# A change to a kernel

A Trainium2 kernel in raw Bass. Each change is traced through the code before it is run; then its result is given, and at the end why.

## The inputs

From the reference program:

~~~python
kernel_name = 'mk_dlrm_tower_d1_rec_r8_6a1820'
~~~

The reference program's inputs, by name, type and shape:

~~~text
dense_ctx: float32 [512, 16]
ids: int32 [512, 32]
tbl_0: float32 [125000, 32]
tbl_1: float32 [12500, 32]
tbl_2: float32 [125000, 32]
tbl_3: float32 [12500, 32]
tbl_4: float32 [125000, 32]
tbl_5: float32 [1000, 32]
tbl_6: float32 [1000, 32]
tbl_7: float32 [12500, 32]
tbl_8: float32 [1250, 32]
tbl_9: float32 [125000, 32]
tbl_10: float32 [1250, 32]
tbl_11: float32 [1250, 32]
tbl_12: float32 [1250, 32]
tbl_13: float32 [1000, 32]
tbl_14: float32 [125000, 32]
tbl_15: float32 [1250, 32]
tbl_16: float32 [125000, 32]
tbl_17: float32 [125000, 32]
tbl_18: float32 [1250, 32]
tbl_19: float32 [12500, 32]
tbl_20: float32 [1000, 32]
tbl_21: float32 [1250, 32]
tbl_22: float32 [1250, 32]
tbl_23: float32 [12500, 32]
tbl_24: float32 [12500, 32]
tbl_25: float32 [1250, 32]
tbl_26: float32 [1000, 32]
tbl_27: float32 [1000, 32]
tbl_28: float32 [12500, 32]
tbl_29: float32 [1000, 32]
tbl_30: float32 [1250, 32]
tbl_31: float32 [1000, 32]
W_top1: float32 [272, 512]
b_top1: float32 [512]
W_top2: float32 [512, 256]
b_top2: float32 [256]
W_top3: float32 [256, 1]
L0_rec_filter_0: float32 [1, 1024, 128]
L0_rec_filter_1: float32 [1, 4096, 128]
~~~

## The kernel

This version passes the check below.

~~~python
from contextlib import ExitStack
import concourse.bass as bass
from concourse import mybir
FIELDS, DIM, BATCH = 32, 32, 512
MAPS = 128
QUARTERS = 128 // FIELDS
ROWS = BATCH // QUARTERS
TILES = 4
CHUNKS = ROWS // TILES
COLS = TILES * 128
RUN = TILES * DIM
SHIFTS = 4
GROUPS = 4
SPLIT = 2
WHOLE = GROUPS - SPLIT
BANK = 512
V_SUMS = [(slice(0, FIELDS), slice(1, GROUPS)), (slice(FIELDS, 2 * FIELDS), slice(0, GROUPS)),
          (slice(2 * FIELDS, 4 * FIELDS), slice(0, GROUPS))]
HEADS = BANK // MAPS
BANKS = FIELDS // HEADS
HALF = BANKS // 2
FEEDS = HALF * HEADS
DRING, ARING = 4, 2
SEL_WIDE = 2 * 128 - QUARTERS
CTX, TOP1, TOP2 = 16, 512, 256
T1, T2 = TOP1 // 128, TOP2 // 128
W_PIECES = BANKS
W_EARLY = 5
W_PIECE = FIELDS * MAPS // W_PIECES
FOLDS = [(slice(2, 9), slice(9, 16)), (slice(2, 5), slice(5, 8)), (slice(2, 4), slice(4, 9, 4))]
WARM_UPS = 14
LEAD = 3
def dlrm_tower(nc, table, ids, dense, w0a, w0b, w0c, w1, wt1, bt1, wt2, bt2, wt3, select, identity, out):
    fp32, f32r, i32 = mybir.dt.float32, mybir.dt.float32r, mybir.dt.int32
    ALU = mybir.AluOpType
    ACT = mybir.ActivationFunctionType
    AX = mybir.AxisListType
    with ExitStack() as ctx:
        def sb(name, shape, dt=fp32):
            return ctx.enter_context(nc.sbuf_tensor(name, shape, dt))
        def sem(name):
            return ctx.enter_context(nc.semaphore(name))
        x_rows = nc.dram_tensor("x_rows", (2, 2 * FIELDS, COLS), fp32, kind="Internal").ap()
        raw_ids = sb("raw_ids", [128, ROWS + 1], i32)
        all_ids = sb("all_ids", [128, ROWS], i32)
        row_ids = [sb(f"row_ids{p}", [128, TILES], i32) for p in range(2)]
        emb = [sb(f"emb{p}", [128, RUN]) for p in range(2)]
        weigh = [sb(f"weigh{p}", [128, TILES, FIELDS]) for p in range(2)]
        x_same = [sb(f"x_same{p}", [128, COLS]) for p in range(2)]
        x_shift = [sb(f"x_shift{p}", [128, GROUPS, COLS]) for p in range(2)]
        x_last = [sb(f"x_last{p}", [3 * FIELDS, COLS]) for p in range(2)]
        z = [sb(f"z{p}", [128, GROUPS, COLS]) for p in range(2)]
        z_last = [sb(f"z_last{p}", [3 * FIELDS, COLS]) for p in range(2)]
        z_hi = sb("z_hi", [128, SPLIT, COLS], f32r)
        z_lo = sb("z_lo", [128, SPLIT, COLS], f32r)
        z_parts = [sb(f"z_parts{p}", [3 * FIELDS, COLS], f32r) for p in range(2)]
        v = sb("v", [128, GROUPS, MAPS])
        v_b = sb("v_b", [128, GROUPS, MAPS])
        v_last = sb("v_last", [3 * FIELDS, MAPS])
        v_hi = sb("v_hi", [128, SPLIT, MAPS], f32r)
        v_lo = sb("v_lo", [128, SPLIT, MAPS], f32r)
        v_parts = sb("v_parts", [3 * FIELDS, MAPS], f32r)
        cur1 = [sb(f"cur1_{p}", [128, COLS]) for p in range(2)]
        cur_hi = [sb(f"cur_hi{p}", [128, COLS], f32r) for p in range(2)]
        cur_lo = [sb(f"cur_lo{p}", [128, COLS], f32r) for p in range(2)]
        w_raw = sb("w_raw", [128, FIELDS * MAPS])
        w_hi = sb("w_hi", [128, FIELDS * MAPS], f32r)
        w_lo = sb("w_lo", [128, FIELDS * MAPS], f32r)
        part = [sb(f"part{p}", [128, TILES, 2, MAPS]) for p in range(2)]
        prod = [sb(f"prod{i}", [128, FEEDS, MAPS]) for i in range(TILES)]
        side = [sb(f"side{p}", [128, TILES, MAPS]) for p in range(2)]
        both = sb("both", [128, TILES, MAPS])
        whole = sb("whole", [128, TILES, MAPS])
        cur2_hi = [sb(f"cur2_hi{p}", [128, TILES, MAPS], f32r) for p in range(2)]
        cur2_lo = [sb(f"cur2_lo{p}", [128, TILES, MAPS], f32r) for p in range(2)]
        sel_wide = sb("sel_wide", [128, SEL_WIDE])
        sel = [sb(f"sel{p}", [128, 128], f32r) for p in range(2)]
        ident = sb("ident", [128, 128])
        pool1 = sb("pool1", [128, TILES, CHUNKS * QUARTERS])
        pool2_rows = sb("pool2_rows", [128, TILES, MAPS])
        pool2 = sb("pool2", [128, BATCH])
        ctx_sb = sb("ctx_sb", [CTX, BATCH])
        wt1_sb = sb("wt1_sb", [128, 2, TOP1])
        wt1_ctx = sb("wt1_ctx", [CTX, TOP1])
        bt1_sb = sb("bt1_sb", [128, T1])
        wt2_sb = sb("wt2_sb", [128, T1, TOP2])
        bt2_sb = sb("bt2_sb", [128, T2])
        wt3_sb = sb("wt3_sb", [128, T2])
        h1 = w_raw[:, 0:T1 * BATCH].rearrange("n (f b) -> n f b", f=T1)
        h2 = w_raw[:, T1 * BATCH:(T1 + T2) * BATCH].rearrange("n (f b) -> n f b", f=T2)
        y_sb = sb("y_sb", [1, BATCH])
        def ps(name):
            return ctx.enter_context(nc.psum_tensor(name, [128, BANK], fp32))
        t_dve = [ps(f"t_dve{r}") for r in range(DRING)]
        t_act = [ps(f"t_act{r}") for r in range(ARING)]
        acc1 = ps("acc1")
        acc_pool2 = ps("acc_pool2")
        ids_loaded, v_loaded, sel_loaded, top_loaded = (
            sem("ids_loaded"), sem("v_loaded"), sem("sel_loaded"), sem("top_loaded"))
        w_loaded = [sem(f"w_loaded{k}") for k in range(W_PIECES)]
        gathered = [sem(f"gathered{p}") for p in range(2)]
        rows_written = [sem(f"rows_written{p}") for p in range(2)]
        x_first = [sem(f"x_first{p}") for p in range(2)]
        x_rest = [sem(f"x_rest{p}") for p in range(2)]
        out_written = sem("out_written")
        ids_ready = sem("ids_ready")
        row_ids_ready = sem("row_ids_ready")
        v_ready, wh_ready, wl_ready = sem("v_ready"), sem("wh_ready"), sem("wl_ready")
        weigh_ready = sem("weigh_ready")
        z_ready = sem("z_ready")
        z_rounded = sem("z_rounded")
        pair_rounded = sem("pair_rounded")
        z_parts_ready = sem("z_parts_ready")
        z_lo_ready = sem("z_lo_ready")
        layer1_done = sem("layer1_done")
        hi_ready, cur1_ready = sem("hi_ready"), sem("cur1_ready")
        lo_ready = sem("lo_ready")
        pool1_ready = sem("pool1_ready")
        dve_bank, act_bank = sem("dve_bank"), sem("act_bank")
        added = sem("added")
        weighed = sem("weighed")
        folded = sem("folded")
        side_ready = sem("side_ready")
        summed = sem("summed")
        sel_ready = sem("sel_ready")
        cur2_hi_ready = sem("cur2_hi_ready")
        cur2_ready = sem("cur2_ready")
        pool2_done = sem("pool2_done")
        pool2_rows_ready, pool2_turned, pool2_ready = sem("pool2_rows_ready"), sem("pool2_turned"), sem("pool2_ready")
        top1_done, top2_done, top3_done = sem("top1_done"), sem("top2_done"), sem("top3_done")
        h1_ready, h2_ready, y_ready = sem("h1_ready"), sem("h2_ready"), sem("y_ready")
        block = ctx.enter_context(nc.Block())
        def wait(eng, s, value):
            if not (isinstance(value, int) and value <= 0):
                eng.wait_ge(s, value)
        def over_chunks(eng, chunk, head=2, tail=2, after_head=None):
            for c in range(head):
                chunk(c, c % 2)
            if after_head is not None:
                after_head()
            with eng.Fori(head // 2, (CHUNKS - tail) // 2) as pair:
                for parity in range(2):
                    chunk(pair * 2 + parity, parity)
            for c in range(CHUNKS - tail, CHUNKS):
                chunk(c, c % 2)
        def before(c, parity):
            return (c - parity) // 2
        @block.sync
        def _(sp):
            sp.dma_start(raw_ids[:, :], ids).then_inc(ids_loaded, 16)
            def chunk(c, p):
                turn = before(c, p) + 1
                wait(sp, layer1_done, c - 1)
                sp.wait_ge(gathered[p], turn * (16 * TILES))
                rows = x_rows[p].rearrange("h (q c) -> q h c", q=QUARTERS)
                sp.dma_start(rows[:, 0:FIELDS], emb[p][:, :]).then_inc(rows_written[p], 16)
                sp.dma_start(rows[:, FIELDS:2 * FIELDS], emb[p][:, :]).then_inc(rows_written[p], 16)
                sp.wait_ge(rows_written[p], turn * (16 * 2))
                src = x_rows[p]
                first, stride = src.offset, COLS
                sp.dma_start(x_same[p][:, :],
                             bass.AP(src.tensor, first, [[0, SHIFTS], [stride, FIELDS], [1, COLS]])).then_inc(x_first[p], 16)
                def shifted(first_group, groups):
                    return bass.AP(src.tensor, first + first_group * stride,
                                   [[GROUPS * stride, SHIFTS], [stride, FIELDS], [1, groups * COLS]])
                sp.dma_start(x_shift[p][:, 0:WHOLE, :].rearrange("p g c -> p (g c)"),
                             shifted(0, WHOLE)).then_inc(x_first[p], 16)
                sp.dma_start(x_last[p][:, :],
                             bass.AP(src.tensor, first + FIELDS // 2 * stride,
                                     [[0, 3], [stride, FIELDS], [1, COLS]])).then_inc(x_rest[p], 16)
                sp.dma_start(x_shift[p][:, WHOLE:GROUPS, :].rearrange("p g c -> p (g c)"),
                             shifted(WHOLE, SPLIT)).then_inc(x_rest[p], 16)
            def top_loads():
                sp.dma_start(ctx_sb[:, :], dense).then_inc(top_loaded, 16)
                sp.dma_start(ident[:, :], identity).then_inc(top_loaded, 16)
                sp.dma_start(wt1_sb[:, :, :], wt1[0:256, :].rearrange("(k p) n -> p k n", p=128)).then_inc(top_loaded, 16)
                sp.dma_start(wt1_ctx[:, :], wt1[256:256 + CTX, :]).then_inc(top_loaded, 16)
                sp.dma_start(bt1_sb[:, :], bt1).then_inc(top_loaded, 16)
                sp.dma_start(wt2_sb[:, :, :], wt2.rearrange("(k p) n -> p k n", p=128)).then_inc(top_loaded, 16)
                sp.dma_start(bt2_sb[:, :], bt2).then_inc(top_loaded, 16)
                sp.dma_start(wt3_sb[:, :], wt3).then_inc(top_loaded, 16)
            over_chunks(sp, chunk, after_head=top_loads)
            sp.wait_ge(y_ready, 1)
            sp.dma_start(out, y_sb[:, :]).then_inc(out_written, 16)
            sp.wait_ge(out_written, 16)
        @block.gpsimd
        def _(pool):
            def stage(c, p):
                wait(pool, rows_written[p], before(c, p) * (16 * 2))
                wait(pool, weigh_ready, c - 1)
                nc.gpsimd.tensor_copy(row_ids[p][:, :], all_ids[:, bass.ds(c * TILES, TILES)]).then_inc(row_ids_ready, 1)
            def gather(p, which):
                for i in which:
                    nc.gpsimd.indirect_dma_start(
                        emb[p][:, i * DIM:(i + 1) * DIM], None, table,
                        bass.IndirectOffsetOnAxis(ap=row_ids[p][:, i:i + 1], axis=0)).then_inc(gathered[p], 16)
            def lower_last(c, p):
                low = slice(0, FIELDS)
                pool.wait_ge(z_rounded, c + 1)
                nc.gpsimd.tensor_tensor(z_parts[p][low, :], z_last[p][low, :], z_parts[p][low, :].bitcast(fp32),
                                        ALU.subtract).then_inc(z_parts_ready, 1)
            def lower_pair(c, p):
                pool.wait_ge(pair_rounded, c)
                pool.wait_ge(layer1_done, c)
                nc.gpsimd.tensor_tensor(z_lo[:, 0, :], z[p][:, WHOLE, :], z_hi[:, 0, :].bitcast(fp32),
                                        ALU.subtract).then_inc(z_parts_ready, 1)
            def fold(c, i, p, staged=None):
                src = prod[i]
                tile = c * TILES + i
                pool.wait_ge(weighed, (tile + 1) * HALF)
                for step, (dst, other) in enumerate(FOLDS):
                    if step > 0:
                        pool.wait_ge(folded, tile * len(FOLDS) + step)
                    nc.gpsimd.tensor_tensor(src[:, dst, :], src[:, dst, :], src[:, other, :], ALU.add).then_inc(folded, 1)
                pool.wait_ge(folded, (tile + 1) * len(FOLDS))
                if i == 0:
                    wait(pool, summed, (c - 1) * 2)
                if staged is not None:
                    pool.wait_ge(row_ids_ready, staged + 1)
                nc.gpsimd.tensor_tensor(side[p][:, i, :], src[:, 2, :], src[:, 3, :], ALU.add).then_inc(side_ready, 1)
            pool.wait_ge(ids_ready, 1)
            for c in range(LEAD):
                stage(c, c % 2)
                pool.wait_ge(row_ids_ready, c + 1)
                gather(c % 2, range(TILES))
            lower_last(0, 0)
            lower_last(1, 1)
            def chunk(c, p):
                ahead = not (isinstance(c, int) and c + LEAD >= CHUNKS)
                if not (isinstance(c, int) and c + 1 >= CHUNKS):
                    lower_pair(c + 1, 1 - p)
                for i in range(TILES):
                    if ahead and i == 0:
                        stage(c + LEAD, (p + LEAD) % 2)
                    fold(c, i, p, staged=c + LEAD if ahead and i == 0 else None)
                    if ahead:
                        gather((p + LEAD) % 2, ((0,), (1,), (2, 3), ())[i])
                if not (isinstance(c, int) and c + 2 >= CHUNKS):
                    lower_last(c + 2, p)
            over_chunks(pool, chunk, tail=4)
        @block.scalar
        def _(act):
            act.dma_start(v[:, :, :], w0a).then_inc(v_loaded, 16)
            act.dma_start(v_b[:, :, :], w0b).then_inc(v_loaded, 16)
            act.dma_start(v_last[:, :], bass.AP(w0c.tensor, w0c.offset, [[0, 3], [MAPS, FIELDS], [1, MAPS]])
                          ).then_inc(v_loaded, 16)
            act.dma_start(sel_wide[:, :], select).then_inc(sel_loaded, 16)
            def load_w(k):
                w = slice(k * W_PIECE, (k + 1) * W_PIECE)
                act.dma_start(w_raw[:, w], w1[:, w]).then_inc(w_loaded[k], 16)
            def upper_w(k):
                w = slice(k * W_PIECE, (k + 1) * W_PIECE)
                act.wait_ge(w_loaded[k], 16)
                nc.scalar.activation(w_hi[:, w], w_raw[:, w], ACT.Copy).then_inc(wh_ready, 1)
            def relu1(c, p):
                act.wait_ge(layer1_done, c + 1)
                wait(act, act_bank, (c - 1) * (TILES * HALF))
                nc.scalar.activation(cur_hi[p][:, :].rearrange("m (i q d) -> m i q d", i=TILES, q=QUARTERS),
                                     acc1[:, :].rearrange("m (q i d) -> m i q d", i=TILES, q=QUARTERS),
                                     ACT.Relu).then_inc(hi_ready, 1)
                wait(act, pool1_ready, c - 1)
                nc.scalar.activation(cur1[p][:, :], acc1[:, :], ACT.Relu).then_inc(cur1_ready, 1)
            def round_last(c, p):
                act.wait_ge(z_ready, c * 3 + 2)
                wait(act, layer1_done, c - 1)
                nc.scalar.activation(z_parts[p][:, :], z_last[p][:, :], ACT.Copy).then_inc(z_rounded, 1)
            def round_pair(c, p):
                act.wait_ge(z_ready, c * 3 + 3)
                act.wait_ge(layer1_done, c)
                nc.scalar.activation(z_hi[:, :, :], z[p][:, WHOLE:GROUPS, :], ACT.Copy).then_inc(pair_rounded, 1)
            def relu2(c, p):
                act.wait_ge(summed, c * 2 + 2)
                wait(act, pool2_done, c - 1)
                nc.scalar.activation(cur2_hi[p][:, :, :], whole[:, :, :], ACT.Relu).then_inc(cur2_hi_ready, 1)
            def weigh_tile(c, i, p):
                tile = c * TILES + i
                wait(act, side_ready, tile - TILES + 1)
                wait(act, added, (tile - TILES) * FEEDS + 2)
                if i == 0:
                    act.wait_ge(weigh_ready, c + 1)
                for k in range(HALF):
                    act.wait_ge(act_bank, tile * HALF + k + 1)
                    for j in range(HEADS):
                        h = HEADS * 2 * k + j
                        last = nc.scalar.activation(prod[i][:, HEADS * k + j, :],
                                                    t_act[k % ARING][:, j * MAPS:(j + 1) * MAPS], ACT.Copy,
                                                    scale=weigh[p][:, i, h:h + 1])
                    last.then_inc(weighed, 1)
            def chunk(c, p):
                for i in range(TILES):
                    weigh_tile(c, i, p)
                    if i == 0 and isinstance(c, int) and c == 0:
                        round_last(1, 1)
                    if i == 0 and not (isinstance(c, int) and c + 1 >= CHUNKS):
                        round_pair(c + 1, 1 - p)
                    if i == 1 and not (isinstance(c, int) and c == 0):
                        relu2(c - 1, 1 - p)
                    if i == 1 and not (isinstance(c, int) and c + 1 >= CHUNKS):
                        relu1(c + 1, 1 - p)
                    if i == 2 and not (isinstance(c, int) and c + 2 >= CHUNKS):
                        round_last(c + 2, p)
            for k in range(W_EARLY):
                load_w(k)
            for k in range(W_EARLY):
                upper_w(k)
            act.wait_ge(x_rest[0], 16 * 2)
            for k in range(W_EARLY, W_PIECES):
                load_w(k)
            round_last(0, 0)
            upper_w(W_EARLY)
            relu1(0, 0)
            for k in range(W_EARLY + 1, W_PIECES):
                upper_w(k)
            over_chunks(act, chunk)
            relu2(CHUNKS - 1, (CHUNKS - 1) % 2)
            act.wait_ge(top_loaded, 16 * 8)
            for f in range(T1):
                act.wait_ge(top1_done, f + 1)
                nc.scalar.activation(h1[:, f, :], t_dve[f][:, :], ACT.Relu, bias=bt1_sb[:, f:f + 1]).then_inc(h1_ready, 1)
            for f in range(T2):
                act.wait_ge(top2_done, f + 1)
                nc.scalar.activation(h2[:, f, :], t_act[f][:, :], ACT.Relu, bias=bt2_sb[:, f:f + 1]).then_inc(h2_ready, 1)
            act.wait_ge(top3_done, 1)
            nc.scalar.activation(y_sb[:, :], acc1[0:1, :], ACT.Copy).then_inc(y_ready, 1)
        @block.vector
        def _(dve):
            dve.wait_ge(ids_loaded, 16)
            nc.vector.tensor_tensor(all_ids[:, :], raw_ids[:, 0:ROWS], raw_ids[:, ROWS:ROWS + 1].to_broadcast([128, ROWS]),
                                    ALU.add).then_inc(ids_ready, 1)
            def transpose(c, p):
                dve.wait_ge(gathered[p], (before(c, p) + 1) * (16 * TILES))
                wait(dve, weighed, (c - 1) * (TILES * HALF))
                wait(dve, added, (c - 1) * (TILES * FEEDS))
                nc.vector.transpose(weigh[p][:, :, :].rearrange("p i h -> p (i h)"), emb[p][:, :]).then_inc(weigh_ready, 1)
            def products(c, p, which):
                turn = before(c, p) + 1
                if which == 0:
                    dve.wait_ge(x_first[p], turn * (16 * 2))
                    wait(dve, layer1_done, c - 1)
                elif which == 2:
                    dve.wait_ge(x_rest[p], turn * (16 * 2))
                if which < 2:
                    g = slice(which * 2, which * 2 + 2)
                    nc.vector.tensor_tensor(z[p][:, g, :], x_shift[p][:, g, :],
                                            x_same[p][:, None, :].to_broadcast([128, 2, COLS]),
                                            ALU.mult).then_inc(z_ready, 1)
                else:
                    nc.vector.tensor_tensor(z_last[p][:, :], x_last[p][:, :], x_same[p][0:3 * FIELDS, :],
                                            ALU.mult).then_inc(z_ready, 1)
            def lower_pair(c, p):
                dve.wait_ge(pair_rounded, c)
                dve.wait_ge(layer1_done, c)
                nc.vector.tensor_tensor(z_lo[:, 1, :], z[p][:, WHOLE + 1, :], z_hi[:, 1, :].bitcast(fp32),
                                        ALU.subtract).then_inc(z_lo_ready, 1)
            def lower(c, p):
                dve.wait_ge(cur1_ready, c + 1)
                wait(dve, act_bank, (c - 1) * (TILES * HALF))
                nc.vector.tensor_tensor(
                    cur_lo[p][:, :].rearrange("m (i q d) -> m i q d", i=TILES, q=QUARTERS),
                    cur1[p][:, :].rearrange("m (q i d) -> m i q d", i=TILES, q=QUARTERS),
                    cur_hi[p][:, :].bitcast(fp32).rearrange("m (i q d) -> m i q d", i=TILES, q=QUARTERS),
                    ALU.subtract).then_inc(lo_ready, 1)
            def pooling1(c, p):
                dst = pool1[:, :, bass.ds(c * QUARTERS, QUARTERS)]
                nc.vector.tensor_reduce(dst.rearrange("m i q -> m q i"),
                                        cur1[p][:, :].rearrange("m (q i d) -> m q i d", i=TILES, q=QUARTERS),
                                        AX.X, ALU.add).then_inc(pool1_ready, 1)
            def add_tile(c, i, p):
                tile = c * TILES + i
                if i == 0:
                    wait(dve, summed, (c - 1) * 2)
                    dve.wait_ge(weigh_ready, c + 1)
                for k in range(HALF):
                    dve.wait_ge(dve_bank, tile * HALF + k + 1)
                    for j in range(HEADS):
                        h, step = HEADS * (2 * k + 1) + j, HEADS * k + j
                        src = t_dve[k % DRING][:, j * MAPS:(j + 1) * MAPS]
                        dst = part[p][:, i, step % 2, :]
                        w = weigh[p][:, i, h:h + 1]
                        if step < 2:
                            if step == 0:
                                dve.wait_ge(weighed, tile * HALF + 1)
                            nc.vector.scalar_tensor_tensor(dst, src, w, prod[i][:, step, :],
                                                           ALU.mult, ALU.add).then_inc(added, 1)
                        else:
                            dve.wait_ge(added, tile * FEEDS + step - 1)
                            nc.vector.scalar_tensor_tensor(dst, src, w, dst, ALU.mult, ALU.add).then_inc(added, 1)
            def finish(c, p):
                dve.wait_ge(added, (c + 1) * (TILES * FEEDS))
                nc.vector.tensor_tensor(both[:, :, :], part[p][:, :, 0, :], part[p][:, :, 1, :], ALU.add).then_inc(summed, 1)
                dve.wait_ge(side_ready, (c + 1) * TILES)
                dve.wait_ge(summed, c * 2 + 1)
                wait(dve, cur2_hi_ready, c)
                nc.vector.tensor_tensor(whole[:, :, :], both[:, :, :], side[p][:, :, :], ALU.add).then_inc(summed, 1)
            def lower2(c, p):
                dve.wait_ge(summed, c * 2 + 2)
                dve.wait_ge(cur2_hi_ready, c + 1)
                wait(dve, pool2_done, c - 1)
                nc.vector.scalar_tensor_tensor(cur2_lo[p][:, :, :], whole[:, :, :], 0.0,
                                               cur2_hi[p][:, :, :].bitcast(fp32), ALU.max,
                                               ALU.subtract).then_inc(cur2_ready, 1)
            def place(c, p):
                wait(dve, pool2_done, c - 1)
                nc.vector.tensor_copy(sel[p][:, :], sel_wide[:, bass.ds(c * -QUARTERS + (CHUNKS - 1) * QUARTERS, 128)]
                                      ).then_inc(sel_ready, 1)
            dve.wait_ge(v_loaded, 48)
            for rows, groups in V_SUMS:
                nc.vector.tensor_tensor(v[rows, groups, :], v[rows, groups, :], v_b[rows, groups, :],
                                        ALU.add).then_inc(v_ready, 1)
            nc.vector.tensor_copy(v_parts[:, :], v_last[:, :]).then_inc(v_ready, 1)
            low = slice(2 * FIELDS, 3 * FIELDS)
            dve.wait_ge(v_ready, len(V_SUMS) + 1)
            nc.vector.tensor_tensor(v_parts[low, :], v_last[low, :], v_parts[low, :].bitcast(fp32),
                                    ALU.subtract).then_inc(v_ready, 1)
            nc.vector.tensor_copy(v_hi[:, :, :], v[:, WHOLE:GROUPS, :]).then_inc(v_ready, 1)
            dve.wait_ge(v_ready, len(V_SUMS) + 3)
            nc.vector.tensor_tensor(v_lo[:, :, :], v[:, WHOLE:GROUPS, :], v_hi[:, :, :].bitcast(fp32),
                                    ALU.subtract).then_inc(v_ready, 1)
            dve.wait_ge(sel_loaded, 16)
            transpose(0, 0)
            def lower_w(k):
                w = slice(k * W_PIECE, (k + 1) * W_PIECE)
                dve.wait_ge(wh_ready, k + 1)
                nc.vector.tensor_tensor(w_lo[:, w], w_raw[:, w], w_hi[:, w].bitcast(fp32), ALU.subtract).then_inc(wl_ready, 1)
            for k in range(W_EARLY):
                lower_w(k)
            for which in (0, 2, 1):
                products(0, 0, which)
            lower_w(W_EARLY)
            lower(0, 0)
            for k in range(W_EARLY + 1, W_PIECES):
                lower_w(k)
            pooling1(0, 0)
            for which in (0, 2, 1):
                products(1, 1, which)
            def chunk(c, p):
                fixed = isinstance(c, int)
                more1, more2 = not (fixed and c + 1 >= CHUNKS), not (fixed and c + 2 >= CHUNKS)
                if more1:
                    transpose(c + 1, 1 - p)
                add_tile(c, 0, p)
                if more1:
                    lower_pair(c + 1, 1 - p)
                if not (fixed and c == 0):
                    finish(c - 1, 1 - p)
                add_tile(c, 1, p)
                if not (fixed and c == 0):
                    lower2(c - 1, 1 - p)
                if more2:
                    products(c + 2, p, 0)
                    products(c + 2, p, 2)
                add_tile(c, 2, p)
                if more1:
                    lower(c + 1, 1 - p)
                    pooling1(c + 1, 1 - p)
                place(c, p)
                add_tile(c, 3, p)
                if more2:
                    products(c + 2, p, 1)
            over_chunks(dve, chunk)
            finish(CHUNKS - 1, (CHUNKS - 1) % 2)
            lower2(CHUNKS - 1, (CHUNKS - 1) % 2)
            dve.wait_ge(pool2_done, CHUNKS)
            nc.vector.tensor_copy(pool2_rows[:, :, :].rearrange("p i n -> p (i n)"), acc_pool2[:, :]).then_inc(pool2_rows_ready, 1)
            dve.wait_ge(pool2_turned, 1)
            nc.vector.tensor_copy(pool2[:, :], t_act[0][:, :]).then_inc(pool2_ready, 1)
        @block.tensor
        def _(pe):
            def layer1(c, p, groups):
                if groups[0] == 0:
                    wait(pe, lo_ready, c)
                    wait(pe, cur1_ready, c)
                for g in groups:
                    if g < WHOLE or (g < GROUPS and isinstance(c, int) and c == 0):
                        if g == 0:
                            pe.wait_ge(z_ready, c * 3 + 1)
                        elif g == WHOLE:
                            pe.wait_ge(z_ready, 3)
                        nc.tensor.matmul(acc1[:, :], v[:, g, :], z[p][:, g, :], start=g == 0, stop=False)
                    elif g < GROUPS:
                        k = g - WHOLE
                        if k == 0:
                            pe.wait_ge(z_parts_ready, c * 2 + 1)
                        else:
                            pe.wait_ge(z_lo_ready, c)
                        nc.tensor.matmul(acc1[:, :], v_hi[:, k, :], z_hi[:, k, :], start=False, stop=False)
                        nc.tensor.matmul(acc1[:, :], v_lo[:, k, :], z_hi[:, k, :], start=False, stop=False)
                        nc.tensor.matmul(acc1[:, :], v_hi[:, k, :], z_lo[:, k, :], start=False, stop=False)
                    else:
                        pe.wait_ge(z_parts_ready, c * 2 + 1)
                        nc.tensor.matmul(acc1[:, :], v_parts[:, :], z_parts[p][:, :], start=False,
                                         stop=True).then_inc(layer1_done, 1)
            def layer2(c, i, p):
                tile = c * TILES + i
                cols = slice(i * 128, (i + 1) * 128)
                if i == 0:
                    pe.wait_ge(hi_ready, c + 1)
                    pe.wait_ge(lo_ready, c + 1)
                for k in range(BANKS):
                    if isinstance(c, int) and c == 0 and i == 0:
                        pe.wait_ge(wl_ready, k + 1)
                    n = tile * HALF + k // 2
                    if k % 2 == 1:
                        bank, done = t_dve[(k // 2) % DRING], dve_bank
                        wait(pe, added, (n - DRING + 1) * HEADS)
                    else:
                        bank, done = t_act[(k // 2) % ARING], act_bank
                        wait(pe, weighed, n - ARING + 1)
                    w = slice(k * BANK, (k + 1) * BANK)
                    nc.tensor.matmul(bank[:, :], cur_hi[p][:, cols], w_hi[:, w], start=True, stop=False)
                    nc.tensor.matmul(bank[:, :], cur_hi[p][:, cols], w_lo[:, w], start=False, stop=False)
                    nc.tensor.matmul(bank[:, :], cur_lo[p][:, cols], w_hi[:, w], start=False, stop=True).then_inc(done, 1)
            def pooling(c, p):
                pe.wait_ge(cur2_ready, c + 1)
                pe.wait_ge(sel_ready, c + 1)
                first, last = isinstance(c, int) and c == 0, isinstance(c, int) and c == CHUNKS - 1
                nc.tensor.matmul(acc_pool2[:, :], sel[p][:, :], cur2_hi[p][:, :, :].rearrange("p i n -> p (i n)"),
                                 start=first, stop=False)
                nc.tensor.matmul(acc_pool2[:, :], sel[p][:, :], cur2_lo[p][:, :, :].rearrange("p i n -> p (i n)"),
                                 start=False, stop=last).then_inc(pool2_done, 1)
            pe.wait_ge(wh_ready, HEADS)
            pe.wait_ge(rows_written[0], 16 * 2)
            for _ in range(WARM_UPS):
                nc.tensor.matmul(acc1[:, :], w_hi[:, 0:128], w_hi[:, 0:BANK], start=True, stop=True)
            pe.wait_ge(v_ready, len(V_SUMS) + 4)
            layer1(0, 0, range(GROUPS + 1))
            def chunk(c, p):
                fixed = isinstance(c, int)
                more = not (fixed and c + 1 >= CHUNKS)
                layer2(c, 0, p)
                if more:
                    layer1(c + 1, 1 - p, range(0, 2))
                layer2(c, 1, p)
                if more:
                    layer1(c + 1, 1 - p, range(2, GROUPS + 1))
                layer2(c, 2, p)
                if not (fixed and c == 0):
                    pooling(c - 1, 1 - p)
                layer2(c, 3, p)
            over_chunks(pe, chunk)
            pe.wait_ge(top_loaded, 16 * 8)
            pe.wait_ge(pool1_ready, CHUNKS)
            for f in range(T1):
                pe.wait_ge(added, (CHUNKS * TILES * HALF - DRING + f + 1) * HEADS)
                rows = slice(f * 128, (f + 1) * 128)
                nc.tensor.matmul(t_dve[f][:, :], wt1_ctx[:, rows], ctx_sb[:, :], start=True, stop=False)
                nc.tensor.matmul(t_dve[f][:, :], wt1_sb[:, 0, rows], pool1[:, :, :].rearrange("n i x -> n (i x)"),
                                 start=False, stop=False)
            pooling(CHUNKS - 1, (CHUNKS - 1) % 2)
            pe.wait_ge(weighed, CHUNKS * TILES * HALF)
            pe.wait_ge(pool2_rows_ready, 1)
            for i in range(TILES):
                last = nc.tensor.transpose(t_act[0][:, i * 128:(i + 1) * 128], pool2_rows[:, i, :], ident[:, :])
            last.then_inc(pool2_turned, 1)
            pe.wait_ge(pool2_ready, 1)
            for f in range(T1):
                nc.tensor.matmul(t_dve[f][:, :], wt1_sb[:, 1, f * 128:(f + 1) * 128], pool2[:, :], start=False,
                                 stop=True).then_inc(top1_done, 1)
            for k in range(T1):
                pe.wait_ge(h1_ready, k + 1)
                for f in range(T2):
                    last = nc.tensor.matmul(t_act[f][:, :], wt2_sb[:, k, f * 128:(f + 1) * 128], h1[:, k, :],
                                            start=k == 0, stop=k == T1 - 1)
                    if k == T1 - 1:
                        last.then_inc(top2_done, 1)
            for k in range(T2):
                pe.wait_ge(h2_ready, k + 1)
                last = nc.tensor.matmul(acc1[0:1, :], wt3_sb[:, k:k + 1], h2[:, k, :], start=k == 0, stop=k == T2 - 1)
            last.then_inc(top3_done, 1)
def kernel(**inputs):
    import numpy as np
    import concourse.bacc as bacc
    from concourse import mybir
    from concourse.bass_utils import run_bass_kernel_spmd
    def host(name):
        return np.asarray(inputs[name])
    tables = [host(f"tbl_{f}") for f in range(FIELDS)]
    starts = np.concatenate([[0], np.cumsum([t.shape[0] for t in tables])[:-1]]).astype(np.int32)
    shift, field = np.arange(SHIFTS * GROUPS)[:, None], np.arange(FIELDS)[None, :]
    w0 = host("L0_rec_filter_0").reshape(FIELDS, FIELDS, MAPS)
    def by_group(a):
        return a.reshape(SHIFTS, GROUPS, FIELDS, MAPS).transpose(0, 2, 1, 3).reshape(128, GROUPS, MAPS)
    arrays = {
        "table": np.concatenate(tables),
        "ids": np.concatenate([host("ids").reshape(QUARTERS, ROWS, FIELDS).transpose(0, 2, 1).reshape(128, ROWS),
                               np.tile(starts, QUARTERS)[:, None]], axis=1),
        "dense": host("dense_ctx").reshape(QUARTERS, CHUNKS, TILES, CTX).transpose(3, 2, 1, 0).reshape(CTX, BATCH),
        "w0a": by_group(w0[field, (field + shift) % FIELDS]),
        "w0b": by_group(w0[(field + shift) % FIELDS, field]),
        "w0c": w0[np.arange(FIELDS), (np.arange(FIELDS) + FIELDS // 2) % FIELDS],
        "w1": host("L0_rec_filter_1").reshape(FIELDS, MAPS, MAPS).transpose(1, 0, 2).reshape(MAPS, FIELDS * MAPS),
        "wt1": host("W_top1"),
        "bt1": host("b_top1").reshape(T1, 128).T,
        "wt2": host("W_top2"),
        "bt2": host("b_top2").reshape(T2, 128).T,
        "wt3": host("W_top3").reshape(T2, 128).T,
        "select": np.pad(np.repeat(np.eye(QUARTERS, dtype=np.float32), DIM, axis=0),
                         ((0, 0), (128 - QUARTERS, 128 - QUARTERS))),
        "identity": np.eye(128, dtype=np.float32),
    }
    nc = bacc.Bacc("TRN2", target_bir_lowering=False, num_devices=1)
    given, args = {}, []
    for name, a in arrays.items():
        a = np.ascontiguousarray(a)
        given[f"{name}_dram"] = a
        args.append(nc.dram_tensor(f"{name}_dram", a.shape, mybir.dt.from_np(a.dtype), kind="ExternalInput").ap())
    args.append(nc.dram_tensor("y_dram", (1, BATCH), mybir.dt.float32, kind="ExternalOutput").ap())
    dlrm_tower(nc, *args)
    result = run_bass_kernel_spmd(nc, [given], core_ids=[0])
    y = result.results[0]["y_dram"]
    return y.reshape(TILES, CHUNKS, QUARTERS).transpose(2, 1, 0).reshape(BATCH, 1)
~~~

## The check

Each version is built for the chip and then run in the instruction-level simulator with its race detector on. The run must end, and the outputs must be finite and agree with the reference within bounds. A version can fail by a data race, a semaphore race, a deadlock, NaN or inf, wrong values, a read of memory that it has not written, or a refusal by the build. The simulator fills memory that was never written with NaN and refuses most reads of bytes that still belong to an earlier tile. The race detector takes semaphore waits and drains, with what follows from them, as order. Queue order serves between TensorE's matmuls and transposes, except in the row-tile case below; on another engine it does not order a compute instruction's write after an earlier compute instruction's read, whatever the distance. It also counts as data races, when nothing orders them, two engines on one PSUM bank and 32-partition quadrant, reads included; two matmuls from different row tiles of one tiling mode into one bank and quadrant; and two Pool instructions in which different Q7 cores both read or both write the same 16 partitions, the cores being counted from each operand's start partition. A wait on an engine's compute instruction covers its earlier compute instructions. Most reads of SBUF or PSUM bytes last written under another tensor's name are refused, padding included.

## Change 1, to the kernel above

~~~diff
--- before.py
+++ after.py
@@ -69,7 +69,6 @@
         part = [sb(f"part{p}", [128, TILES, 2, MAPS]) for p in range(2)]
         prod = [sb(f"prod{i}", [128, FEEDS, MAPS]) for i in range(TILES)]
         side = [sb(f"side{p}", [128, TILES, MAPS]) for p in range(2)]
-        both = sb("both", [128, TILES, MAPS])
         whole = sb("whole", [128, TILES, MAPS])
         cur2_hi = [sb(f"cur2_hi{p}", [128, TILES, MAPS], f32r) for p in range(2)]
         cur2_lo = [sb(f"cur2_lo{p}", [128, TILES, MAPS], f32r) for p in range(2)]
@@ -77,17 +76,21 @@
         sel = [sb(f"sel{p}", [128, 128], f32r) for p in range(2)]
         ident = sb("ident", [128, 128])
         pool1 = sb("pool1", [128, TILES, CHUNKS * QUARTERS])
-        pool2_rows = sb("pool2_rows", [128, TILES, MAPS])
-        pool2 = sb("pool2", [128, BATCH])
         ctx_sb = sb("ctx_sb", [CTX, BATCH])
-        wt1_sb = sb("wt1_sb", [128, 2, TOP1])
         wt1_ctx = sb("wt1_ctx", [CTX, TOP1])
         bt1_sb = sb("bt1_sb", [128, T1])
-        wt2_sb = sb("wt2_sb", [128, T1, TOP2])
         bt2_sb = sb("bt2_sb", [128, T2])
         wt3_sb = sb("wt3_sb", [128, T2])
-        h1 = w_raw[:, 0:T1 * BATCH].rearrange("n (f b) -> n f b", f=T1)
-        h2 = w_raw[:, T1 * BATCH:(T1 + T2) * BATCH].rearrange("n (f b) -> n f b", f=T2)
+        wt1_hi, wt1_lo = sb("wt1_hi", [128, 2, TOP1], f32r), sb("wt1_lo", [128, 2, TOP1], f32r)
+        wt2_hi, wt2_lo = sb("wt2_hi", [128, T1, TOP2], f32r), sb("wt2_lo", [128, T1, TOP2], f32r)
+        wt1_raw = w_raw[:, 0:2 * TOP1].rearrange("p (k n) -> p k n", k=2)
+        wt2_raw = w_raw[:, 2 * TOP1:2 * TOP1 + T1 * TOP2].rearrange("p (k n) -> p k n", k=T1)
+        h2 = w_raw[:, 2 * TOP1 + T1 * TOP2:2 * TOP1 + T1 * TOP2 + T2 * BATCH].rearrange("n (f b) -> n f b", f=T2)
+        pool1_hi, pool1_lo = z_hi[:, 0, :], z_lo[:, 0, :]
+        pool2_rows = x_same[0].rearrange("x (i n) -> x i n", i=TILES)
+        h1 = z[0]
+        h1_hi, h1_lo = (w[:, 0:T1 * BATCH].rearrange("n (f b) -> n f b", f=T1) for w in (w_hi, w_lo))
+        pool2_hi, pool2_lo = (w[:, T1 * BATCH:(T1 + 1) * BATCH] for w in (w_hi, w_lo))
         y_sb = sb("y_sb", [1, BATCH])
         def ps(name):
             return ctx.enter_context(nc.psum_tensor(name, [128, BANK], fp32))
@@ -126,9 +129,15 @@
         cur2_hi_ready = sem("cur2_hi_ready")
         cur2_ready = sem("cur2_ready")
         pool2_done = sem("pool2_done")
-        pool2_rows_ready, pool2_turned, pool2_ready = sem("pool2_rows_ready"), sem("pool2_turned"), sem("pool2_ready")
+        pool2_rows_ready = sem("pool2_rows_ready")
+        pool2_turned = sem("pool2_turned")
+        pool2_hi_ready, pool2_lo_ready = sem("pool2_hi_ready"), sem("pool2_lo_ready")
+        top_parts_ready = sem("top_parts_ready")
+        last_side_ready = sem("last_side_ready")
+        h1_hi_ready = sem("h1_hi_ready")
+        h1_steps = sem("h1_steps")
         top1_done, top2_done, top3_done = sem("top1_done"), sem("top2_done"), sem("top3_done")
-        h1_ready, h2_ready, y_ready = sem("h1_ready"), sem("h2_ready"), sem("y_ready")
+        h2_ready, y_ready = sem("h2_ready"), sem("y_ready")
         block = ctx.enter_context(nc.Block())
         def wait(eng, s, value):
             if not (isinstance(value, int) and value <= 0):
@@ -171,12 +180,13 @@
                 sp.dma_start(x_shift[p][:, WHOLE:GROUPS, :].rearrange("p g c -> p (g c)"),
                              shifted(WHOLE, SPLIT)).then_inc(x_rest[p], 16)
             def top_loads():
+                sp.wait_ge(wl_ready, W_PIECES)
                 sp.dma_start(ctx_sb[:, :], dense).then_inc(top_loaded, 16)
                 sp.dma_start(ident[:, :], identity).then_inc(top_loaded, 16)
-                sp.dma_start(wt1_sb[:, :, :], wt1[0:256, :].rearrange("(k p) n -> p k n", p=128)).then_inc(top_loaded, 16)
+                sp.dma_start(wt1_raw, wt1[0:256, :].rearrange("(k p) n -> p k n", p=128)).then_inc(top_loaded, 16)
                 sp.dma_start(wt1_ctx[:, :], wt1[256:256 + CTX, :]).then_inc(top_loaded, 16)
                 sp.dma_start(bt1_sb[:, :], bt1).then_inc(top_loaded, 16)
-                sp.dma_start(wt2_sb[:, :, :], wt2.rearrange("(k p) n -> p k n", p=128)).then_inc(top_loaded, 16)
+                sp.dma_start(wt2_raw, wt2.rearrange("(k p) n -> p k n", p=128)).then_inc(top_loaded, 16)
                 sp.dma_start(bt2_sb[:, :], bt2).then_inc(top_loaded, 16)
                 sp.dma_start(wt3_sb[:, :], wt3).then_inc(top_loaded, 16)
             over_chunks(sp, chunk, after_head=top_loads)
@@ -218,6 +228,10 @@
                 if staged is not None:
                     pool.wait_ge(row_ids_ready, staged + 1)
                 nc.gpsimd.tensor_tensor(side[p][:, i, :], src[:, 2, :], src[:, 3, :], ALU.add).then_inc(side_ready, 1)
+            def split_top(raw, hi, lo, done):
+                nc.gpsimd.tensor_copy(hi, raw).then_inc(top_parts_ready, 1)
+                pool.wait_ge(top_parts_ready, done + 1)
+                nc.gpsimd.tensor_tensor(lo, raw, hi.bitcast(fp32), ALU.subtract).then_inc(top_parts_ready, 1)
             pool.wait_ge(ids_ready, 1)
             for c in range(LEAD):
                 stage(c, c % 2)
@@ -229,7 +243,18 @@
                 ahead = not (isinstance(c, int) and c + LEAD >= CHUNKS)
                 if not (isinstance(c, int) and c + 1 >= CHUNKS):
                     lower_pair(c + 1, 1 - p)
+                if isinstance(c, int) and c == CHUNKS - LEAD:
+                    pool.wait_ge(top_loaded, 16 * 8)
+                    split_top(wt1_raw, wt1_hi[:, :, :], wt1_lo[:, :, :], 0)
+                if isinstance(c, int) and c == CHUNKS - 2:
+                    split_top(wt2_raw, wt2_hi[:, :, :], wt2_lo[:, :, :], 2)
+                if isinstance(c, int) and c == CHUNKS - 1:
+                    pool.wait_ge(layer1_done, CHUNKS)
+                    pool.wait_ge(pool1_ready, CHUNKS)
+                    split_top(pool1[:, :, :].rearrange("n i x -> n (i x)"), pool1_hi, pool1_lo, 4)
                 for i in range(TILES):
+                    if isinstance(c, int) and c * TILES + i == CHUNKS * TILES - 1:
+                        continue
                     if ahead and i == 0:
                         stage(c + LEAD, (p + LEAD) % 2)
                     fold(c, i, p, staged=c + LEAD if ahead and i == 0 else None)
@@ -313,10 +338,12 @@
                 upper_w(k)
             over_chunks(act, chunk)
             relu2(CHUNKS - 1, (CHUNKS - 1) % 2)
+            act.wait_ge(pool2_turned, 1)
+            nc.scalar.activation(pool2_hi, t_act[0][:, :], ACT.Copy).then_inc(pool2_hi_ready, 1)
             act.wait_ge(top_loaded, 16 * 8)
             for f in range(T1):
                 act.wait_ge(top1_done, f + 1)
-                nc.scalar.activation(h1[:, f, :], t_dve[f][:, :], ACT.Relu, bias=bt1_sb[:, f:f + 1]).then_inc(h1_ready, 1)
+                nc.scalar.activation(h1_hi[:, f, :], t_dve[f][:, :], ACT.Relu, bias=bt1_sb[:, f:f + 1]).then_inc(h1_hi_ready, 1)
             for f in range(T2):
                 act.wait_ge(top2_done, f + 1)
                 nc.scalar.activation(h2[:, f, :], t_act[f][:, :], ACT.Relu, bias=bt2_sb[:, f:f + 1]).then_inc(h2_ready, 1)
@@ -385,13 +412,23 @@
                         else:
                             dve.wait_ge(added, tile * FEEDS + step - 1)
                             nc.vector.scalar_tensor_tensor(dst, src, w, dst, ALU.mult, ALU.add).then_inc(added, 1)
+            def last_side(p):
+                dve.wait_ge(weighed, CHUNKS * TILES * HALF)
+                nc.vector.tensor_reduce(side[p][:, TILES - 1, :], prod[TILES - 1][:, 2:FEEDS, :].rearrange("x h n -> x n h"),
+                                        AX.X, ALU.add).then_inc(last_side_ready, 1)
             def finish(c, p):
                 dve.wait_ge(added, (c + 1) * (TILES * FEEDS))
-                nc.vector.tensor_tensor(both[:, :, :], part[p][:, :, 0, :], part[p][:, :, 1, :], ALU.add).then_inc(summed, 1)
-                dve.wait_ge(side_ready, (c + 1) * TILES)
+                wait(dve, cur2_hi_ready, c)
+                wait(dve, cur2_ready, c)
+                nc.vector.tensor_tensor(whole[:, :, :], part[p][:, :, 0, :], part[p][:, :, 1, :], ALU.add).then_inc(summed, 1)
+                if isinstance(c, int) and c == CHUNKS - 1:
+                    dve.wait_ge(side_ready, CHUNKS * TILES - 1)
+                    last_side(p)
+                    dve.wait_ge(last_side_ready, 1)
+                else:
+                    dve.wait_ge(side_ready, (c + 1) * TILES)
                 dve.wait_ge(summed, c * 2 + 1)
-                wait(dve, cur2_hi_ready, c)
-                nc.vector.tensor_tensor(whole[:, :, :], both[:, :, :], side[p][:, :, :], ALU.add).then_inc(summed, 1)
+                nc.vector.tensor_tensor(whole[:, :, :], whole[:, :, :], side[p][:, :, :], ALU.add).then_inc(summed, 1)
             def lower2(c, p):
                 dve.wait_ge(summed, c * 2 + 2)
                 dve.wait_ge(cur2_hi_ready, c + 1)
@@ -461,9 +498,18 @@
             finish(CHUNKS - 1, (CHUNKS - 1) % 2)
             lower2(CHUNKS - 1, (CHUNKS - 1) % 2)
             dve.wait_ge(pool2_done, CHUNKS)
-            nc.vector.tensor_copy(pool2_rows[:, :, :].rearrange("p i n -> p (i n)"), acc_pool2[:, :]).then_inc(pool2_rows_ready, 1)
+            nc.vector.tensor_copy(pool2_rows.rearrange("x i n -> x (i n)"), acc_pool2[:, :]).then_inc(pool2_rows_ready, 1)
             dve.wait_ge(pool2_turned, 1)
-            nc.vector.tensor_copy(pool2[:, :], t_act[0][:, :]).then_inc(pool2_ready, 1)
+            dve.wait_ge(pool2_hi_ready, 1)
+            nc.vector.tensor_tensor(pool2_lo, t_act[0][:, :], pool2_hi.bitcast(fp32), ALU.subtract).then_inc(pool2_lo_ready, 1)
+            dve.wait_ge(top_loaded, 16 * 8)
+            for f in range(T1):
+                dve.wait_ge(h1_hi_ready, f + 1)
+                nc.vector.tensor_scalar(h1[:, f, :], t_dve[f][:, :], bt1_sb[:, f:f + 1], 0.0, ALU.add, ALU.max
+                                        ).then_inc(h1_steps, 1)
+                dve.wait_ge(h1_steps, 2 * f + 1)
+                nc.vector.tensor_tensor(h1_lo[:, f, :], h1[:, f, :], h1_hi[:, f, :].bitcast(fp32), ALU.subtract
+                                        ).then_inc(h1_steps, 1)
         @block.tensor
         def _(pe):
             def layer1(c, p, groups):
@@ -539,28 +585,37 @@
                 layer2(c, 3, p)
             over_chunks(pe, chunk)
             pe.wait_ge(top_loaded, 16 * 8)
-            pe.wait_ge(pool1_ready, CHUNKS)
+            pe.wait_ge(top_parts_ready, 2 * 3)
             for f in range(T1):
                 pe.wait_ge(added, (CHUNKS * TILES * HALF - DRING + f + 1) * HEADS)
                 rows = slice(f * 128, (f + 1) * 128)
                 nc.tensor.matmul(t_dve[f][:, :], wt1_ctx[:, rows], ctx_sb[:, :], start=True, stop=False)
-                nc.tensor.matmul(t_dve[f][:, :], wt1_sb[:, 0, rows], pool1[:, :, :].rearrange("n i x -> n (i x)"),
-                                 start=False, stop=False)
+                for w, x in ((wt1_hi, pool1_hi), (wt1_lo, pool1_hi), (wt1_hi, pool1_lo)):
+                    nc.tensor.matmul(t_dve[f][:, :], w[:, 0, rows], x, start=False, stop=False)
             pooling(CHUNKS - 1, (CHUNKS - 1) % 2)
             pe.wait_ge(weighed, CHUNKS * TILES * HALF)
             pe.wait_ge(pool2_rows_ready, 1)
             for i in range(TILES):
                 last = nc.tensor.transpose(t_act[0][:, i * 128:(i + 1) * 128], pool2_rows[:, i, :], ident[:, :])
             last.then_inc(pool2_turned, 1)
-            pe.wait_ge(pool2_ready, 1)
+            pe.wait_ge(pool2_hi_ready, 1)
             for f in range(T1):
-                nc.tensor.matmul(t_dve[f][:, :], wt1_sb[:, 1, f * 128:(f + 1) * 128], pool2[:, :], start=False,
+                for w in (wt1_hi, wt1_lo):
+                    nc.tensor.matmul(t_dve[f][:, :], w[:, 1, f * 128:(f + 1) * 128], pool2_hi, start=False, stop=False)
+            pe.wait_ge(pool2_lo_ready, 1)
+            for f in range(T1):
+                nc.tensor.matmul(t_dve[f][:, :], wt1_hi[:, 1, f * 128:(f + 1) * 128], pool2_lo, start=False,
                                  stop=True).then_inc(top1_done, 1)
             for k in range(T1):
-                pe.wait_ge(h1_ready, k + 1)
+                pe.wait_ge(h1_hi_ready, k + 1)
                 for f in range(T2):
-                    last = nc.tensor.matmul(t_act[f][:, :], wt2_sb[:, k, f * 128:(f + 1) * 128], h1[:, k, :],
-                                            start=k == 0, stop=k == T1 - 1)
+                    for w in (wt2_hi, wt2_lo):
+                        nc.tensor.matmul(t_act[f][:, :], w[:, k, f * 128:(f + 1) * 128], h1_hi[:, k, :],
+                                         start=k == 0 and w is wt2_hi, stop=False)
+                pe.wait_ge(h1_steps, 2 * k + 2)
+                for f in range(T2):
+                    last = nc.tensor.matmul(t_act[f][:, :], wt2_hi[:, k, f * 128:(f + 1) * 128], h1_lo[:, k, :],
+                                            start=False, stop=k == T1 - 1)
                     if k == T1 - 1:
                         last.then_inc(top2_done, 1)
             for k in range(T2):
~~~

### Trace

1. The diff, hunk by hunk.
- Buffers: `both`, `pool2_rows`, `pool2`, `wt1_sb` and `wt2_sb` go. f32r `wt1_hi/lo` and `wt2_hi/lo` come. Views are set on `w_raw` (`wt1_raw`, `wt2_raw`, `h2`), `z_hi`/`z_lo` (`pool1_hi/lo`), `x_same[0]` (`pool2_rows`), `z[0]` (`h1`) and `w_hi`/`w_lo` (`h1_hi/lo`, `pool2_hi/lo`).
- Semaphores: `pool2_ready` and `h1_ready` go; `pool2_hi_ready`, `pool2_lo_ready`, `top_parts_ready`, `last_side_ready`, `h1_hi_ready`, `h1_steps` come.
- SP: `top_loads` waits `wl_ready` 8; two DMAs land in `w_raw`.
- Pool: three `split_top` calls; the fold of tile 127 is skipped.
- ACT: writes `pool2_hi`, then `h1_hi`.
- DVE: `last_side`, in-place `whole`, `pool2_lo`, `h1`, `h1_lo`.
- PE: the top matmuls on `wt1_sb` and `wt2_sb` become f32r triples.

2. Space, bytes per partition. Through `v_parts`: 67,620. The three `cur` pairs: 12,288, giving 79,908. `w_raw/hi/lo`: 49,152, giving 129,060. `part` 8,192, `prod` 32,768, `side` 4,096, `whole` 2,048, `cur2` 8,192: 184,356. `sel_wide` 1,008, `sel` 1,024, `ident` 512, `pool1` 2,048, `ctx_sb` 2,048, `wt1_ctx` 2,048, the biases and `wt3_sb` 32: 193,076. The new weights add 16,384, and `y_sb` 2,048: 211,508. The Trainium skill gives about 208 KiB usable, so about 1,300 are left. Rounding each odd tensor up to 32 bytes costs about 140. It fits, narrowly; small builder constants are not visible.

3. Does the DMA into `w_raw` overtake a reader? `w_raw` is read by `upper_w` on ACT and by `lower_w` on DVE. `lower_w(7)` waits `wh_ready` 8 and raises `wl_ready` to 8, and SP waits `sp.wait_ge(wl_ready, W_PIECES)`. Both readers are finished, and the earlier loads were awaited through `w_loaded`. Ranges are 0:1024, 1024:2048 and 2048:3072 of 4096, so they are disjoint.

4. Can that SP wait hang? `lower_w(7)` needs `upper_w(7)`, after `relu1(0,0)`, after `layer1(0)`. That needs chunk 0's x loads and `lower_last(0)`, which Pool reaches after three stages. Stage 2 needs `rows_written[0]` 32 and `weigh_ready` 1, both from chunk 0. SP chunk 2 is not required. The eight DMAs still give `top_loaded` 128.

5. Pool splits. CHUNKS is 128/4 = 32 and Pool's tail is 4, so 28 to 31 are ints and the tests for 29, 30 and 31 all fire. `top_parts_ready`: copy 1, wait 1, subtract 2; copy 3, wait 3, subtract 4; copy 5, wait 5, subtract 6. PE waits 6. All increments come from Pool, so no other increment meets a wait.

6. `pool1_hi` overwrites `z_hi[:, 0, :]`. Old readers are Pool's own `lower_pair(31)` and PE's `layer1(31)`. Queue order would not protect Pool's own write after read. However, `lower_pair(31)` raises `z_parts_ready` to 63, PE waits `c * 2 + 1` = 63, then raises `layer1_done` to 32, and Pool runs `pool.wait_ge(layer1_done, CHUNKS)`. The same chain covers `z_lo[:, 0, :]`. DVE touches only index 1.

7. Does the wait in Pool's chunk 31 deadlock? `layer1(31)` and `pooling1(31)` run in chunk 30 of PE and DVE. ACT's tiles there need `side_ready` tile−3, at most 120 for tile 123; Pool has finished chunk 30's folds by then. `finish(29)` needs 120, also met. No cycle.

8. Skipped fold. `c * TILES + i` = 127 skips only the fold; `ahead` is False there, so no gather is lost. The folds sum heads 2 to 15: 7 + 7, then 3 + 3, with leftovers 4 and 8, then 2 + 3. `prod[TILES - 1][:, 2:FEEDS, :]` with FEEDS = 16 covers the same 14. Pool ends at `side_ready` 127; DVE waits exactly 127, and ACT's largest wait is 124. `dve.wait_ge(weighed, 512)` covers ACT's writes to `prod[3]`.

9. Does `last_side` write `side[1][:, 3, :]` against an old access? Pool wrote it for chunk 29 and DVE read it in `finish(29)`, raising `summed` to 60. Pool waited 60 at tile 124, and DVE then waits 127 on `side_ready`; both are ordered. The final add waits `last_side_ready` 1.

10. In-place `whole`. `finish(c)` overwrites bytes read by `relu2(c-1)` and `lower2(c-1)`. Waits `cur2_hi_ready, c` and `cur2_ready, c` cover them. At c = 0 both are dropped, with no earlier reader. At c = 1 the value 1 was raised earlier in chunk 1 (`lower2(0)`). The second add waits `summed` c·2+1; `relu2` waits c·2+2, so it never sees the half sum.

11. `x_same[0]` as `pool2_rows`: its last readers are `products(30, 0, …)`. Their `z_ready` 93 was awaited by ACT's `round_pair(30)`, which leads through PE to `pool2_done` 32, awaited by DVE. `rearrange` is called on the tensor itself, not on a slice; such a call is an available form, though the kernel otherwise slices its SBUF tensors first. `z[0]` as `h1` follows the same chain.

12. `w_hi`/`w_lo` reuse. ACT writes `pool2_hi` after `pool2_turned`, which PE raises after all of `layer2`. DVE writes `pool2_lo` after the same semaphore. `h1_hi` waits `top1_done`; `h1_lo` follows `h1_hi_ready`. Columns 0:2048 and 2048:2560 are disjoint, and tensor names are unchanged.

13. PSUM banks. The skill makes simultaneous reads by ACT and DVE a collision. `t_act[0]`: ACT reads, then DVE waits `pool2_hi_ready`. PE rewrites it only after `pool2_lo_ready`. `t_dve[f]`: ACT reads first, DVE waits `h1_hi_ready` f+1 while ACT moves to another bank. PE's later `t_dve` matmuls precede their own `top1_done`.

14. Accumulation. `t_dve[f]` starts with the `wt1_ctx` matmul; all else accumulates, each in its own bank. `t_act[f]` starts only at k = 0 with `wt2_hi`. Mixed fp32 and f32r groups already occur in `layer1`. `acc1` is unchanged.

15. `h1_steps` goes 2f+1, then 2f+2; PE waits 2k+2. The DVE form is add bias, then max 0, matching ACT's Relu, so `h1 - h1_hi` is the rounding remainder. `bt1_sb` is covered by DVE's new `top_loaded` wait. GpSimd touches only SBUF; its f32r output already occurs in `lower_pair`.

16. No fault was found. The riskiest new access is `pool1_hi` over `z_hi`, closed by `pool.wait_ge(layer1_done, CHUNKS)`. Residual doubt lies with the roughly 1.3 KiB of space left and `rearrange` on the bare tensor. The forecast is that the version should pass.

Verdict before the run: it passes the check (chance of passing: 83 in 100).

### Result

The version passed the check.

## Why change 1 passed

A near version failed with a data race:

~~~text
PsumBankConflict: PSUM bank conflict (core 0): Activation READ(acc_pool2) and the earlier DVE READ(acc_pool2) both use PSUM bank 7, partitions 0-31, and nothing orders them: the earlier instruction is DVE instruction #2417 and engine Activation is only synchronized with DVE instructions through #2416.
Prior Instruction I-3000 : DVE TensorCopy wait:S[pool2_done]>=32 out=[dt.float32@x_same0_set+256:[[512, 128], [1, 256]]] in=[dt.float32@acc_pool2_set+256:[[512, 128], [1, 256]]]  update:S[pool2_rows_ready]++1
[cut]
~~~

From that version to this one:

~~~diff
--- before.py
+++ after.py
@@ -339,8 +339,4 @@
             over_chunks(act, chunk)
             relu2(CHUNKS - 1, (CHUNKS - 1) % 2)
-            act.wait_ge(pool2_done, CHUNKS)
-            half = slice(0, TILES // 2)
-            nc.scalar.activation(pool2_rows[:, half, :], acc_pool2[:, :].rearrange("x (i n) -> x i n", i=TILES)[:, half, :],
-                                 ACT.Copy).then_inc(pool2_rows_ready, 1)
             act.wait_ge(pool2_turned, 1)
             nc.scalar.activation(pool2_hi, t_act[0][:, :], ACT.Copy).then_inc(pool2_hi_ready, 1)
@@ -503,7 +499,5 @@
             lower2(CHUNKS - 1, (CHUNKS - 1) % 2)
             dve.wait_ge(pool2_done, CHUNKS)
-            half = slice(TILES // 2, TILES)
-            nc.vector.tensor_copy(pool2_rows[:, half, :], acc_pool2[:, :].rearrange("x (i n) -> x i n", i=TILES)[:, half, :]
-                                  ).then_inc(pool2_rows_ready, 1)
+            nc.vector.tensor_copy(pool2_rows.rearrange("x i n -> x (i n)"), acc_pool2[:, :]).then_inc(pool2_rows_ready, 1)
             dve.wait_ge(pool2_turned, 1)
             dve.wait_ge(pool2_hi_ready, 1)
@@ -511,9 +505,8 @@
             dve.wait_ge(top_loaded, 16 * 8)
             for f in range(T1):
-                dve.wait_ge(top1_done, f + 1)
+                dve.wait_ge(h1_hi_ready, f + 1)
                 nc.vector.tensor_scalar(h1[:, f, :], t_dve[f][:, :], bt1_sb[:, f:f + 1], 0.0, ALU.add, ALU.max
                                         ).then_inc(h1_steps, 1)
                 dve.wait_ge(h1_steps, 2 * f + 1)
-                dve.wait_ge(h1_hi_ready, f + 1)
                 nc.vector.tensor_tensor(h1_lo[:, f, :], h1[:, f, :], h1_hi[:, f, :].bitcast(fp32), ALU.subtract
                                         ).then_inc(h1_steps, 1)
@@ -602,5 +595,5 @@
             pooling(CHUNKS - 1, (CHUNKS - 1) % 2)
             pe.wait_ge(weighed, CHUNKS * TILES * HALF)
-            pe.wait_ge(pool2_rows_ready, 2)
+            pe.wait_ge(pool2_rows_ready, 1)
             for i in range(TILES):
                 last = nc.tensor.transpose(t_act[0][:, i * 128:(i + 1) * 128], pool2_rows[:, i, :], ident[:, :])
~~~

The weak place is the tail, where ScalarE and VectorE both take results out of PSUM. The skill's PSUM page decides it: two engines on one bank and 32-partition quadrant collide, reads against reads included, even on disjoint columns. The message applies the same rule.

In the near version, ACT ran `act.wait_ge(pool2_done, CHUNKS)` and read one half of `acc_pool2`, while DVE, behind its own `pool2_done` wait of 32, read the other half. Both halves lie in PSUM bank 7. A shared producer wait orders each reader after PE but not the readers against each other. The message names both reads and says Activation is synchronized only through DVE #2416, one short of #2417.

Here one instruction, `nc.vector.tensor_copy(pool2_rows.rearrange("x i n -> x (i n)"), acc_pool2[:, :])`, is the sole reader, so PE's count drops from 2 to 1.

For `t_dve[f]`, both engines still read, and `dve.wait_ge(h1_hi_ready, f + 1)` puts DVE after ACT. The near version waited `top1_done` on both engines there, a likely second conflict (not run on its own). For `t_act[0]`, `dve.wait_ge(pool2_hi_ready, 1)` does the same. The buffer reuse holds through `wl_ready` 8 for `w_raw`, `layer1_done` 32 for `z_hi` and `z_lo`, `pool2_done` 32 for `x_same[0]`, and `pool2_turned` for `w_hi` and `w_lo`.

On a chip. No chip run of this version is shown, and a pass in the simulator leaves that open.

The trace in hindsight. The forecast was right. Step 13 decided it: it applied the read-against-read bank rule to `t_act[0]` and `t_dve[f]` and quoted the semaphores that separate the two readers. It did not list `acc_pool2`, whose only reader is the DVE copy behind `pool2_done` 32. The recount agrees: 211,508 bytes, about 1,300 left, 140 of rounding, `z_parts_ready` 63, `side_ready` 127 and 124, `summed` 60. Two doubts rested on unseen builder behaviour, the space reserve in step 2 and `rearrange` on the bare tensor in step 11; the pass settles both for the build.

To carry over. When a PSUM evacuation is shared between ScalarE and VectorE, check that a semaphore orders the two readers against each other on every bank and 32-partition quadrant that both read; disjoint columns and a common wait on the producing matmul do not.
